# A change to a kernel

A Trainium2 kernel in raw Bass. Each change is traced through the code before it is run; then its result is given, and at the end why.

## The inputs

From the reference program:

~~~python
kernel_name = 'mk_sandwich_d1_jaxref_r4_7f2b18'
~~~

The reference program's inputs, by name, type and shape:

~~~text
L0_attn_x: float32 [16, 1024, 256]
L0_attn_w_qkv: float32 [256, 768]
L0_attn_w_proj: float32 [256, 256]
L0_ffn_W_base: float32 [256, 256]
L0_ffn_b_base: float32 [256]
L0_ffn_Wd1: float32 [8, 256, 64]
L0_ffn_bd1: float32 [8, 64]
L0_ffn_Wd2: float32 [8, 64, 256]
L0_ffn_bd2: float32 [8, 256]
L0_ffn_Wa_down: float32 [8, 256, 64]
L0_ffn_ba_down: float32 [8, 64]
L0_ffn_Wa_up: float32 [8, 64, 256]
L0_ffn_ba_up: float32 [8, 256]
~~~

## The kernel

This version passes the check below. Parts that the changes do not touch are left out, as marked.

~~~python
from contextlib import ExitStack
import concourse.bass as bass
from concourse import mybir
F32 = mybir.dt.float32
F16 = mybir.dt.float16
U32 = mybir.dt.uint32
ALU = mybir.AluOpType
ACT = mybir.ActivationFunctionType
AX = mybir.AxisListType
class Signal:
    def __init__(self, sem, per_batch, unit=1):
        self.sem, self.per_batch, self.unit = sem, per_batch, unit
    def at(self, batch, events):
        return (batch * self.per_batch + events) * self.unit
def first(batch):
    return isinstance(batch, int) and batch == 0
def sandwich_kernel(nc, x, w_qkv, w_proj, W_base, b_base, Wd1, bd1, Wd2, bd2, Wa_down, ba_down, Wa_up, ba_up, out):
    B, N, C = x.shape
    P = 128
    T = N // P
    KC = C // P
    HEADS, M = 16, 64
    D = C // HEADS
    PAIRS = HEADS // 2
    GROUP = N // M
    NE, _, HID = Wd1.shape
    EP = NE // 2
    EH = NE * HID
    HALF = N // 2
    EPS = 1e-5
    TINY = 1e-15
    FOLD = 128.0
# ... lines 33 to 41 stand in the diff
            return ctx.enter_context(nc.sbuf_tensor(name, shape, dt))
        def sig(name, per_batch, unit=1):
            return Signal(ctx.enter_context(nc.semaphore(name)), per_batch, unit)
        identf = sb("identf", [P, P])
        ident = sb("ident", [P, P], F16)
        onesf = sb("onesf", [P, HD2])
        sel32 = sb("sel32", [P, HD2])
# ... lines 49 to 58 left out
        score_scale = sb("score_scale", [P, 1])
# ... lines 60 to 62 left out
        hid_sc = sb("hid_sc", [P, 4])
# ... lines 64 to 70 left out
        R2 = sb("R2", [P, EP, GR])
# ... lines 72 to 77 left out
        xres = sb("xres", [P, T, C])
        yout = sb("yout", [P, T, C])
# ... lines 80 to 82 left out
        nmr = sb("nmr", [P, 4, T])
        vtmp = sb("vtmp", [P, 4, T])
# ... lines 85 to 90 stand in the diff
        ao = QS[:, :, :].rearrange("p a n -> p (a n)").bitcast(F32)[:, 0:T * C].rearrange("p (t c) -> p t c", t=T)
        KlB = sb("KlB", [P, PAIRS, P], F16)
        QlB = sb("QlB", [P, PAIRS, P], F16)
# ... lines 94 to 101 stand in the diff
        F3T = sb("F3T", [2 * PAIRS, P], F16)
        mx1 = sb("mx1", [P, T, HEADS])
        nm1 = sb("nm1", [P, T, PAIRS, 2])
# ... lines 105 to 110 stand in the diff
        X = sb("X", [P, PAIRS, XA])
        T1 = sb("T1", [P, PAIRS, XA])
        K2Tc = T1[:, :, :].rearrange("p a n -> p (a n)")[:, 0:PAIRS * M].rearrange("p (a m) -> p a m", a=PAIRS)
        G7 = sb("G7", [P, PAIRS, M])
        Bc = sb("Bc", [P, PAIRS, M])
        Wt = sb("Wt", [P, 2, P])
        u325 = sb("u325", [P, PAIRS, D])
        Z = sb("Z", [P, 3, PAIRS, D])
        Yblk = sb("Yblk", [P, PAIRS, HD2])
# ... lines 120 to 126 stand in the diff
        x2c = sb("x2c", [P, 2, T])
        x2col = sb("x2col", [P, 2])
# ... lines 129 to 131 left out
        dsel = sb("dsel", [P, 2, KC, HID], F16)
        usel = sb("usel", [HID + 1, C])
# ... lines 134 to 136 left out
        ringF = [ctx.enter_context(nc.psum_tensor(f"ringF{i}", [P, 512], F32)) for i in range(2)]
        NS = [ctx.enter_context(nc.psum_tensor(f"NS{i}", [P, 512], F32)) for i in range(2)]
        KV = ctx.enter_context(nc.psum_tensor("KV", [P, 512], F32))
# ... lines 140 to 158 left out
        freed = {kind: sig("freed_" + kind, n) for kind, n in kinds.items()}
# ... lines 160 to 185 left out
        s_apart = ctx.enter_context(nc.semaphore("apart"))
# ... lines 187 to 202 left out
        k2t_full = sig("k2t_full", 2)
        k2t_blk = sig("k2t_blk", 2)
        ct_full = sig("ct_full", 1)
        cb_full = sig("cb_full", 1)
        dm = sig("dm", 4)
# ... lines 208 to 210 left out
        f3T = sig("f3T", 1)
        fold3 = sig("fold3", 1, 16)
# ... lines 213 to 221 stand in the diff
        ns_x = sig("ns_x", 2 * 5)
        ns_g = sig("ns_g", 5)
# ... lines 224 to 228 left out
        xn2 = sig("xn2", T)
        x2hi = sig("x2hi", 2)
# ... lines 231 to 237 stand in the diff
        sel = sig("selected", 3)
        hid_done = sig("hid_done", 2)
# ... lines 240 to 242 left out
        wtmp = E[:, :, :].rearrange("p a n -> p (a n)")
        f_qkv = wtmp[:, 0:KC * 3 * C].rearrange("p (k n) -> p k n", k=KC)
# ... lines 245 to 262 left out
        f_bb = xres[HID:HID + 1, 4, :]
        fsel = yout[0:2 * PAIRS, 6, 0:PAIRS]
        hm4 = xres[:, 5, 0:8].rearrange("p (q j) -> p q j", j=2)
        N_LOADS = 2 + KC * 2 + 1 + 1 + 6
        block = ctx.enter_context(nc.Block())
# ... lines 268 to 274 stand in the diff
            return pool.affine_select(out=t, in_=t, compare_op=op, fill=fill, base=base, pattern=pattern,
                                      channel_multiplier=cm)
        @block.sync
        def _(sp):
# ... lines 279 to 299 left out
            sp.wait_ge(s_setp.sem, POOL_CONSTS)
# ... lines 301 to 305 left out
            def residual(b):
                if not first(b):
                    sp.wait_ge(y_done.sem, y_done.at(b - 1, 2))
                    sp.sem_inc(s_apart, 1)
                sp.dma_start(xres[:, :, :], tok(x[b, :, :])).then_inc(x_res.sem, 16)
            def store(b):
                sp.wait_ge(y_done.sem, y_done.at(b, 2))
                sp.sem_inc(s_apart, 1)
                sp.dma_start(tok(out[b, :, :]), yout[:, :, :]).then_inc(y_out.sem, 16)
            def transposes(b):
                if not first(b):
                    sp.wait_ge(full["pk"].sem, full["pk"].at(b - 1, 8))
                    sp.sem_inc(s_apart, 1)
                    sp.wait_ge(full["pv"].sem, full["pv"].at(b - 1, 4))
                    sp.sem_inc(s_apart, 1)
                for g in range(2):
                    sp.wait_ge(xlo.sem, xlo.at(b, g + 1))
                    sp.sem_inc(s_apart, 1)
                    sp.dma_start_transpose(xT[:, 4 * g:4 * g + 4, :, :, :].rearrange("p t a k n -> p (t a k) n"),
                                           xin16[:, 4 * g:4 * g + 4, :].rearrange("p t c -> p (t c)")).then_inc(xt_in.sem, 16)
            def transposes2(b):
                if b > 0:
                    sp.wait_ge(full["ff"].sem, full["ff"].at(b - 1, 4))
                    sp.sem_inc(s_apart, 1)
                for g in range(2):
                    sp.wait_ge(x2lo.sem, x2lo.at(b, g + 1))
                    sp.sem_inc(s_apart, 1)
                    sp.dma_start_transpose(x2T[:, 4 * g:4 * g + 4, :, :, :].rearrange("p t a k n -> p (t a k) n"),
                                           x16[:, 4 * g:4 * g + 4, :, :].rearrange("p t a c -> p (t a c)")).then_inc(x2t_in[g].sem, 16)
            def fold_rows3(b):
                sp.wait_ge(freed["f3"].sem, freed["f3"].at(b, 1))
                sp.sem_inc(s_apart, 1)
                sp.dma_start(QlB[96:96 + 2 * PAIRS, :, :], F3T[:, :].unsqueeze(1).to_broadcast([2 * PAIRS, PAIRS, P]))\
                    .then_inc(fold3.sem, 16)
            def body(b, more):
                if more:
                    sp.wait_ge(full["pl"].sem, full["pl"].at(b, 1))
                    sp.sem_inc(s_apart, 1)
                    sp.wait_ge(xt_in.sem, xt_in.at(b, 2))
                    sp.sem_inc(s_apart, 1)
                    sp.dma_start(xin[:, :, :], tok(x[b + 1, :, :])).then_inc(x_in.sem, 16)
                for j in range(4):
                    if j == 2:
                        if not first(b):
                            sp.wait_ge(x1_done.sem, x1_done.at(b - 1, 2))
                            sp.sem_inc(s_apart, 1)
# ... lines 352 to 354 left out
                    sp.sem_inc(s_apart, 1)
# ... lines 356 to 363 left out
                sp.sem_inc(s_apart, 1)
# ... lines 365 to 379 left out
        def _(pool):
            made = [0]
            def step(ins):
                made[0] += 1
                ins.then_inc(s_setp.sem, 1)
                pool.wait_ge(s_setp.sem, made[0])
# ... lines 386 to 403 left out
            def inverse_std(b, i, eps):
                pool.wait_ge(st_done[i].sem, st_done[i].at(b, 2 * T))
                pool.sem_inc(s_apart, 1)
                pool.tensor_scalar(vtmp[:, i, :], mv[:, i, :, 1], eps[:, 0:1], None, ALU.add).then_inc(rs_done[i].sem, 1)
                pool.wait_ge(rs_done[i].sem, rs_done[i].at(b, 1))
                pool.sem_inc(s_apart, 1)
                pool.tensor_tensor(rstd[:, i, :], vtmp[:, i, :], neg_half[:, :].to_broadcast([P, T]), ALU.pow).then_inc(rs_done[i].sem, 1)
                pool.wait_ge(rs_done[i].sem, rs_done[i].at(b, 2))
                pool.sem_inc(s_apart, 1)
                pool.tensor_tensor(vtmp[:, i, :], mv[:, i, :, 0], rstd[:, i, :], ALU.mult).then_inc(rs_done[i].sem, 1)
                pool.wait_ge(rs_done[i].sem, rs_done[i].at(b, 3))
                pool.sem_inc(s_apart, 1)
# ... lines 416 to 421 left out
                pool.sem_inc(s_apart, 1)
# ... lines 423 to 425 left out
            def norm1(b):
                inverse_std(b, 0, eps_ln)
                for g in range(2):
                    if g:
                        pool.wait_ge(xhi.sem, xhi.at(b, 1))
                        pool.sem_inc(s_apart, 1)
                        pool.wait_ge(xlo.sem, xlo.at(b, 1))
                        pool.sem_inc(s_apart, 1)
                    else:
                        if not first(b):
                            pool.wait_ge(xhi.sem, xhi.at(b - 1, 2))
                            pool.sem_inc(s_apart, 1)
# ... lines 438 to 441 left out
                    pool.sem_inc(s_apart, 1)
                    pool.tensor_tensor(xin16[:, g * G:(g + 1) * G, C:2 * C], xtmp[:, :, :],
                                       xin16[:, g * G:(g + 1) * G, 0:C], ALU.subtract).then_inc(xlo.sem, 1)
            def attn_residual(b):
                inverse_std(b, 1, eps_attn)
# ... lines 447 to 452 stand in the diff
                    pool.wait_ge(y_out.sem, y_out.at(b - 1, 1))
                    pool.sem_inc(s_apart, 1)
                for t in range(T):
                    affine_norm(yout[:, t, :], xres[:, t, :], 2, t).then_inc(xn2.sem, 1)
                for g in range(2):
                    pool.wait_ge(x2hi.sem, x2hi.at(b, g + 1))
                    pool.sem_inc(s_apart, 1)
                    pool.tensor_tensor(x16[:, g * G:(g + 1) * G, 1, :], yout[:, g * G:(g + 1) * G, :],
                                       x16[:, g * G:(g + 1) * G, 0, :], ALU.subtract).then_inc(x2lo.sem, 1)
            def ffn_residual(b):
                inverse_std(b, 3, eps_ffn)
                for t in range(T):
                    affine_norm(yout[:, t, :], yout[:, t, :], 3, t).then_inc(yn.sem, 1)
                for g in range(2):
                    pool.wait_ge(yn.sem, yn.at(b, (g + 1) * G))
                    pool.sem_inc(s_apart, 1)
                    pool.tensor_tensor(yout[:, g * G:(g + 1) * G, :], yout[:, g * G:(g + 1) * G, :],
                                       xres[:, g * G:(g + 1) * G, :], ALU.add).then_inc(y_done.sem, 1)
# ... lines 471 to 476 stand in the diff
                    ffn_residual(b - 1)
# ... lines 478 to 489 left out
            step(affine(pool, kf, ALU.not_equal, FOLD, 0, [[-4, PAIRS], [-1, 2], [0, M]], 1))
# ... lines 491 to 496 stand in the diff
            assert made[0] == POOL_CONSTS, made[0]
# ... lines 498 to 505 left out
        def _(act):
            A = nc.scalar.activation
            act.wait_ge(s_setp.sem, POOL_FOLD)
            A(KS[0:2 * PAIRS, :, :], fsel.unsqueeze(2).to_broadcast([2 * PAIRS, PAIRS, N]), ACT.Copy).then_inc(s_fold.sem, 1)
# ... lines 510 to 512 left out
            def halves1(b, groups):
                for g in groups:
                    act.wait_ge(xn1.sem, xn1.at(b, g + 1))
                    A(xin16[:, 4 * g:4 * g + 4, 0:C], xtmp[:, :, :], ACT.Copy).then_inc(xhi.sem, 1)
# ... lines 517 to 535 left out
            def landmark_stack(b):
                for k in range(2):
                    A(KlB[0:96, :, :].rearrange("p (g q) n -> p q g n", g=2)[:, 2 * k:2 * k + 2, :, :],
                      take(b, "lk", k)[0:96, :].rearrange("p (q g n) -> p q g n", q=2, g=2), ACT.Copy).then_inc(freed["lk"].sem, 1)
                A(KlC[0:96, :, :].rearrange("p (g q) m -> p q g m", g=2),
                  take(b, "lk", 2)[0:96, :].rearrange("p (q g m) -> p q g m", q=4, g=2), ACT.Copy).then_inc(freed["lk"].sem, 1)
                for k in range(2):
                    A(QlB[0:96, :, :].rearrange("p (g q) n -> p q g n", g=2)[:, 2 * k:2 * k + 2, :, :],
                      take(b, "lq", k)[0:96, :].rearrange("p (q g n) -> p q g n", q=2, g=2), ACT.Copy).then_inc(freed["lq"].sem, 1)
            def values(b, ks):
                for k in ks:
                    A(V[:, 2 * k:2 * k + 2, :, :], take(b, "pv", k)[:, :].rearrange("p (t a d) -> p t a d", t=2, a=PAIRS),
                      ACT.Copy).then_inc(freed["pv"].sem, 1)
            def kernel2_exp(b):
# ... lines 550 to 558 stand in the diff
            def fold_rows1(b):
                A(F1T, take(b, "f1", 0)[0:4 * PAIRS, :].bitcast(F16), ACT.Copy).then_inc(freed["f1"].sem, 1)
# ... lines 561 to 572 stand in the diff
            def ns_copy(b, k):
                for q in range(2):
                    act.wait_ge(ns_b.sem, ns_b.at(b, 2 * k + q + 1))
                    A(T1[:, 4 * q:4 * q + 4, :], NS[q][:, 0:4 * XA].rearrange("p (a n) -> p a n", a=4), ACT.Copy)\
# ... lines 577 to 581 left out
            def halves2(b, groups):
                if not first(b):
                    act.wait_ge(full["gr"].sem, full["gr"].at(b - 1, EP))
                for g in groups:
                    act.wait_ge(xn2.sem, xn2.at(b, 4 * g + 4))
                    A(x16[:, 4 * g:4 * g + 4, 0, :], yout[:, 4 * g:4 * g + 4, :], ACT.Copy).then_inc(x2hi.sem, 1)
            def sums2(b):
                A(xsum[:, :], take(b, "xs", 0)[:, 0:KC], ACT.Copy).then_inc(freed["xs"].sem, 1)
            def hidden(b, t):
                A(H[:, 0, t, :], take(b, "h", t)[:, :], ACT.Relu).then_inc(h_hi.sem, 1)
            def adapter(b):
                for k in range(2):
                    if k == 0:
                        act.wait_ge(sel.sem, sel.at(b, 3))
                    A(hid[0:HID, k * HALF:(k + 1) * HALF], take(b, "dn", k)[0:HID, :], ACT.Relu,
                      scale=scale_w[0:HID, 3:4], bias=bsel[:, 0:1]).then_inc(freed["dn"].sem, 1)
# ... lines 598 to 600 left out
            def body(b, more):
# ... lines 602 to 621 left out
                for k in range(16):
                    exp3(b, k)
                    if k == 6:
                        kernel2_transposed(b)
                    if ffn and k in (1, 3, 5, 7):
                        hidden(b - 1, 4 + k // 2)
                fold_rows1(b)
                for k in range(5):
                    ns_copy(b, k)
                    if ffn and k == 4:
                        adapter(b - 1)
# ... lines 633 to 664 left out
        def _(pe):
            MM = nc.tensor.matmul
            TR = nc.tensor.transpose
# ... lines 668 to 671 left out
            TR(NS[0][0:HID, 16:24], f_bd, identf[0:NE, 0:NE]).then_inc(s_setpe.sem, 1)
# ... lines 673 to 784 left out
            def halves(dst, left, right, p):
                for e in range(2):
                    r = slice(e * M, (e + 1) * M)
                    ins = MM(dst[r, :], left[r, p, :], right(r, e, p), start=True, stop=True)
                return ins
            def kernel2_transpose(b):
                pe.wait_ge(k2.sem, k2.at(b, 5))
                if not first(b):
# ... lines 793 to 807 stand in the diff
                    ins = halves(NS[0][:, p * M:(p + 1) * M], K2Tc, lambda r, e, p: K2Tc[r, p, :], p)
                ins.then_inc(a0_full.sem, 1)
# ... lines 810 to 836 left out
            def scores3(b, k):
# ... lines 838 to 840 left out
                ps = get(b, "s3", k)
                rows = 96 + 2 * PAIRS
                for j in range(GP):
                    p = g * GP + j
                    ins = MM(ps[:, j * P:(j + 1) * P], KS[0:rows, p, t * P:(t + 1) * P], QlB[0:rows, p, :], start=True, stop=True)
# ... lines 846 to 868 stand in the diff
                    pe.wait_ge(fold1.sem, fold1.at(b, 1))
                ps = get(b, "s1", k)
                done(MM(ps[:, :], KlB[:, p, :], QS[:, p, h * HALF:(h + 1) * HALF], start=True, stop=True), "s1")
# ... lines 872 to 878 stand in the diff
                        pe.wait_ge(ns_x.sem, ns_x.at(b, 2 * k - 1 + q))
                    for p in range(4 * q, 4 * q + 4):
                        ins = halves(NS[q][:, (p % 4) * XA:(p % 4 + 1) * XA], X[:, :, 0:M], lambda r, e, p: X[r, p, :], p)
# ... lines 882 to 904 left out
            def sum_exponentials(b, i):
                pe.wait_ge(freed["s1"].sem, freed["s1"].at(b, GP * (i + 1)))
# ... lines 907 to 930 left out
            def channel_sums(b):
                pe.wait_ge(x2hi.sem, x2hi.at(b, 2))
                pe.wait_ge(x2lo.sem, x2lo.at(b, 2))
# ... lines 934 to 942 left out
            def hidden(b, t):
# ... lines 944 to 947 left out
                for kc in range(KC):
                    for a, c in PASSES:
                        ins = MM(ps[:, :], x2T[:, t, a, kc, :], wd1[:, c, kc, :], start=n == 0, stop=n == 5)
                        n += 1
                done(ins, "h")
# ... lines 953 to 967 stand in the diff
            def losses(b):
# ... lines 969 to 971 left out
                MM(ps[0:1, 0:NE], onesf[:, 0:1], accx[:, :, :].rearrange("p q e -> p (q e)"), start=True, stop=False)
                for k in range(KC):
                    ins = MM(ps[0:1, 0:NE], xsum[:, k:k + 1], m2b2T[:, k, :], start=False, stop=k == KC - 1)
# ... lines 975 to 1002 left out
            def body(b, more):
                ffn_too = not first(b)
# ... lines 1005 to 1016 left out
                if ffn_too:
# ... lines 1018 to 1020 left out
                if ffn_too:
                    for t in (1, 2, 3):
                        hidden(b - 1, t)
# ... lines 1024 to 1031 stand in the diff
                        hidden(b - 1, 4 + k // 2)
                    if k == 10:
# ... lines 1034 to 1044 stand in the diff
                for k in range(5):
                    ns_first(b, k)
                    if ffn_too and k < 3:
                        gram(b - 1, k + 1, range(0, T // 2))
                    elif ffn_too and k == 3:
                        losses(b - 1)
                    elif ffn_too:
# ... lines 1052 to 1102 left out
        def _(dve):
            V_ = nc.vector
            made = [0]
            def step(ins):
                made[0] += 1
                ins.then_inc(s_set.sem, 1)
                dve.wait_ge(s_set.sem, made[0])
# ... lines 1110 to 1116 left out
            def aggregate(b, i):
                dve.wait_ge(st_done[i].sem, st_done[i].at(b, T))
                dve.sem_inc(s_apart, 1)
# ... lines 1120 to 1171 left out
            step(V_.tensor_tensor(wup[HID:HID + 1, :, :], wup[HID:HID + 1, :, :],
                                  f_bb.unsqueeze(1).to_broadcast([1, NE, C]), ALU.add))
            step(V_.tensor_scalar(wup[:, :, :], wup[:, :, :], inv_w[0:HID + 1, 2:3], None, ALU.mult))
            dve.wait_ge(s_setpe.sem, 4)
            dve.wait_ge(s_setp.sem, POOL_CONSTS)
            for e in range(2):
                rows = slice(e * HID, (e + 1) * HID)
# ... lines 1179 to 1184 stand in the diff
            step(ins)
            for q in range(EP):
                V_.tensor_scalar(R2[:, q, P:P + C], f_w2[:, q, :], hid_sc[:, 1:2], rcol[:, q:q + 1], ALU.mult, ALU.add)
            step(V_.tensor_scalar(b2sq[:, :], NS[1][0:1, 0:NE], float(N), None, ALU.mult))
# ... lines 1189 to 1195 left out
            def attn_residual(b):
                dve.wait_ge(x_res.sem, x_res.at(b, 1))
                for g in range(2):
                    rows = slice(g * T // 2, (g + 1) * T // 2)
                    dve.wait_ge(ao_done.sem, ao_done.at(b, (g + 1) * T // 2))
                    V_.tensor_tensor(xres[:, rows, :], xres[:, rows, :], ao[:, rows, :], ALU.add).then_inc(x1_done.sem, 1)
            def pooled(b):
                dve.wait_ge(xl_hi.sem, xl_hi.at(b, 1))
                V_.tensor_tensor(xlT[:, 1, :, :], take(b, "pl", 0)[:, 0:P].rearrange("p (k m) -> p k m", k=KC),
                                 xlT[:, 0, :, :], ALU.subtract).then_inc(freed["pl"].sem, 1)
            def staged(b, ks):
                for k in ks:
                    j, h = k // 2, k % 2
                    dve.wait_ge(pk_hi.sem, pk_hi.at(b, k + 1))
                    cols = slice(h * HALF, (h + 1) * HALF)
                    V_.tensor_tensor(stage[:, j % 2, 1, cols], bank("pk", k)[:, :], stage[:, j % 2, 0, cols],
                                     ALU.subtract).then_inc(freed["pk"].sem, 1)
            def landmarks(b):
                for n, kind in enumerate(("kl", "ql")):
# ... lines 1215 to 1218 left out
                    for h in range(2):
                        cols = slice(h * M, (h + 1) * M)
# ... lines 1221 to 1223 left out
            bcast = lambda v, n: v.unsqueeze(2).to_broadcast([v.shape[0], PAIRS, n])
            def kernel2_softmax(b):
                dve.wait_ge(s2_full.sem, s2_full.at(b, 1))
                s2 = NS[0][:, :].rearrange("p (a m) -> p a m", a=PAIRS)
                V_.reduce_max(st2[:, 0, :], s2, AX.X).then_inc(k2.sem, 1)
                dve.wait_ge(k2.sem, k2.at(b, 1))
                V_.tensor_tensor(K2c[:, :, :], s2, bcast(st2[:, 0, :], M), ALU.subtract).then_inc(k2.sem, 1)
            def kernel2_normalise(b):
                dve.wait_ge(k2e.sem, k2e.at(b, 1))
                V_.reduce_sum(st2[:, 1, :], K2c[:, :, :], AX.X).then_inc(k2.sem, 1)
                dve.wait_ge(k2.sem, k2.at(b, 3))
                V_.reciprocal(st2[:, 2, :], st2[:, 1, :]).then_inc(k2.sem, 1)
                dve.wait_ge(k2.sem, k2.at(b, 4))
                V_.tensor_tensor(K2c[:, :, :], K2c[:, :, :], bcast(st2[:, 2, :], M), ALU.mult).then_inc(k2.sem, 1)
            def denominator_sums(b):
                dve.wait_ge(k2t_blk.sem, k2t_blk.at(b, 2))
# ... lines 1240 to 1251 stand in the diff
                                 ALU.mult).then_inc(a0_done.sem, 1)
            def maxima3(b, k):
                V_.reduce_max(mx3[:, k // 2, k % 2:k % 2 + 1], take(b, "m3", k)[:, :], AX.X).then_inc(freed["m3"].sem, 1)
            def fold3_rows(b):
# ... lines 1256 to 1262 left out
                V_.tensor_tensor(F3[:, :, 1], nm3[:, 1, :], F3[:, :, 0], ALU.subtract).then_inc(m3_step.sem, 1)
# ... lines 1264 to 1267 left out
            def fold1_rows(b):
# ... lines 1269 to 1272 left out
                dve.wait_ge(m1_step.sem, m1_step.at(b, 1))
                F = flat(F1[:, :, :, :])
# ... lines 1275 to 1291 stand in the diff
                else:
                    dve.wait_ge(a0_done.sem, a0_done.at(b, 1))
                V_.scalar_tensor_tensor(out=G7[:, :, :], in0=X[:, :, 0:M], scalar=1.75,
                                        in1=eye_ns[:, :].unsqueeze(1).to_broadcast([P, PAIRS, M]),
                                        op0=ALU.mult, op1=ALU.subtract).then_inc(ns_g.sem, 1)
            def thin_start(b):
                dve.wait_ge(ns_x.sem, ns_x.at(b, 10))
                V_.tensor_scalar(u325[:, :, :], X[:, :, M:XA], 3.25, None, ALU.mult).then_inc(u_done.sem, 1)
            def ns_b_blocks(b, k):
                dve.wait_ge(ns_g.sem, ns_g.at(b, k + 1))
                for q in range(2):
                    dve.wait_ge(ns_full.sem, ns_full.at(b, 4 * k + q + 1))
                    ps = NS[q][:, 0:4 * XA].rearrange("p (a n) -> p a n", a=4)
                    V_.scalar_tensor_tensor(out=Bc[:, 4 * q:4 * q + 4, :], in0=ps[:, :, 0:M], scalar=-0.25,
                                            in1=G7[:, 4 * q:4 * q + 4, :], op0=ALU.mult, op1=ALU.add).then_inc(ns_b.sem, 1)
            def ns_update(b, k):
                for q in range(2):
                    dve.wait_ge(ns_full.sem, ns_full.at(b, 4 * k + q + 3))
                    ps = NS[q][:, 0:4 * XA].rearrange("p (a n) -> p a n", a=4)
                    V_.scalar_tensor_tensor(out=X[:, 4 * q:4 * q + 4, :], in0=X[:, 4 * q:4 * q + 4, :], scalar=3.25,
                                            in1=ps, op0=ALU.mult, op1=ALU.add).then_inc(ns_x.sem, 1)
            def thin(b, i):
                dve.wait_ge(th_full.sem, th_full.at(b, i + 1))
                ps = NS[i % 2][:, 0:PAIRS * D].rearrange("p (a d) -> p a d", a=PAIRS)
                if i < 2:
                    V_.scalar_tensor_tensor(out=Z[:, i, :, :], in0=X[:, :, M:XA], scalar=(7.0, 15.0)[i], in1=ps,
                                            op0=ALU.mult, op1=ALU.subtract).then_inc(th_done.sem, 1)
                elif i == 2:
                    dve.wait_ge(u_done.sem, u_done.at(b, 1))
                    V_.scalar_tensor_tensor(out=Z[:, 2, :, :], in0=ps, scalar=-0.25, in1=u325[:, :, :],
                                            op0=ALU.mult, op1=ALU.add).then_inc(th_done.sem, 1)
# ... lines 1323 to 1326 left out
            def invert_sums(b, i, part):
                cols = slice((i // 2) * HALF + part * HALF // 2, (i // 2) * HALF + (part + 1) * HALF // 2)
# ... lines 1329 to 1336 left out
                V_.tensor_tensor(half, half, take(b, "sv", i)[:, :], ALU.mult).then_inc(freed["sv"].sem, 1)
            def hidden(b, t):
# ... lines 1339 to 1345 stand in the diff
                dve.wait_ge(x2s.sem, x2s.at(b, 1))
                V_.tensor_tensor(x2c[:, 1, :], x2c[:, 0, :], rstd[:, 2, :], ALU.mult).then_inc(x2s.sem, 1)
                dve.wait_ge(x2s.sem, x2s.at(b, 2))
                V_.reduce_sum(x2col[:, 0:1], x2c[:, 1, :], AX.X).then_inc(x2s.sem, 1)
                dve.wait_ge(x2s.sem, x2s.at(b, 3))
                V_.tensor_scalar(x2col[:, 1:2], x2col[:, 0:1], float(C), None, ALU.mult).then_inc(x2s.sem, 1)
            def gram(b, q):
                if q == 0:
                    if not first(b):
                        dve.wait_ge(freed["gr"].sem, freed["gr"].at(b - 1, EP))
                else:
                    dve.wait_ge(freed["gr"].sem, freed["gr"].at(b, q))
                V_.tensor_tensor_reduce(out=take(b, "gr", q)[:, 0:GR], in0=bank("gr", q)[:, 0:GR], in1=R2[:, q, :], scale=1.0, scalar=0.0,
                                        op0=ALU.mult, op1=ALU.add, accum_out=acc[:, q:q + 1]).then_inc(freed["gr"].sem, 1)
            def losses(b):
                dve.wait_ge(freed["gr"].sem, freed["gr"].at(b, EP))
# ... lines 1362 to 1365 left out
            def route(b):
                V_.scalar_tensor_tensor(out=negl[:, :], in0=take(b, "ls", 0)[0:1, 0:NE], scalar=-1.0, in1=b2sq[:, :],
                                        op0=ALU.mult, op1=ALU.subtract).then_inc(freed["ls"].sem, 1)
                dve.wait_ge(freed["ls"].sem, freed["ls"].at(b, 1))
                dve.sem_inc(s_apart, 1)
                V_.max(top8[:, :], negl[:, :]).then_inc(rt.sem, 1)
                dve.wait_ge(rt.sem, rt.at(b, 1))
                dve.sem_inc(s_apart, 1)
                V_.max_index(idx8[:, :], top8[:, :], negl[:, :]).then_inc(rt.sem, 1)
                dve.wait_ge(rt.sem, rt.at(b, 2))
                dve.sem_inc(s_apart, 1)
# ... lines 1377 to 1381 left out
            def body(b, more):
# ... lines 1383 to 1400 left out
                for k in range(16):
# ... lines 1402 to 1417 left out
                        denominator_maxima(b)
                    if k == 13:
# ... lines 1420 to 1427 stand in the diff
                    if ffn and k == 0:
                        gram(b - 1, 0)
                    ns_update(b, k)
                    if k < 4:
                        ns_linear(b, k + 1)
                        if ffn and k < 3:
                            gram(b - 1, k + 1)
# ... lines 1435 to 1498 left out
~~~

## The check

Each version is built for the chip and then run in the instruction-level simulator with its race detector on. The run must end, and the outputs must be finite and agree with the reference within bounds. A version can fail by a data race, a semaphore race, a deadlock, NaN or inf, wrong values, a read of memory that it has not written, or a refusal by the build. The simulator fills memory that was never written with NaN and refuses most reads of bytes that still belong to an earlier tile.

## Change 1, to the kernel above

~~~diff
--- before.py
+++ after.py
@@ -33,9 +33,11 @@
     XA = M + D
     HD2 = 2 * D
     GP = P // HD2
-    GR = P + C
+    GR = P + C + P
     ESLOTS = 8
     SHIFT = 1.0
+    VW = 2 * HD2 + 1
+    DM = 272
     ctx = ExitStack()
     with ctx:
         def sb(name, shape, dt=F32):
@@ -85,6 +87,7 @@
         xT = sb("xT", [P, T, 2, KC, P], F16)
         xlT = sb("xlT", [P, 2, KC, M], F16)
         stage = sb("stage", [P, 2, 2, N], F16)
+        E16 = yout[:, :, :].bitcast(F16).rearrange("p t c -> p (t c)").rearrange("p (s h n) -> p s h n", s=4, h=2)
         svT = stage[:, :, :, :].rearrange("p a b n -> p (a b n)").bitcast(F32).rearrange("p (k n) -> p k n", k=KC)
         QS = sb("QS", [P, PAIRS, N], F16)
         KS = sb("KS", [P, PAIRS, N], F16)
@@ -94,8 +97,9 @@
         KlC = sb("KlC", [P, PAIRS, M], F16)
         LB = sb("LB", [P, 2, 2, 2, P], F16)
         LC = sb("LC", [P, 2, 2, M], F16)
-        V = sb("V", [P, T, PAIRS, HD2])
+        V16 = sb("V16", [P, T, PAIRS, 2 * HD2 + 2], F16)
         E = sb("E", [P, ESLOTS, HALF])
+        V = E[:, 4:8, :].rearrange("p k n -> p (k n)").rearrange("p (t a d) -> p t a d", t=T, a=PAIRS)
         mx3 = sb("mx3", [P, PAIRS, 2])
         nm3 = sb("nm3", [P, 2, PAIRS])
         F3 = sb("F3", [P, PAIRS, 2], F16)
@@ -105,6 +109,9 @@
         F1 = sb("F1", [P, T, PAIRS, 4], F16)
         F1T = LB[0:4 * PAIRS, :, :, :, :].rearrange("p a b g n -> p (a b g n)")
         st2 = sb("st2", [P, 4, PAIRS])
+        rden = sb("rden", [P, PAIRS])
+        vsum = sb("vsum", [P, PAIRS, D])
+        kvs = sb("kvs", [P, PAIRS, VW])
         K2c = sb("K2c", [P, PAIRS, M])
         dmax = sb("dmax", [PAIRS, 2])
         cinv = sb("cinv", [P, PAIRS])
@@ -120,7 +127,7 @@
         dmaxb = Wt[0:PAIRS, 0, :].rearrange("p (j m) -> p j m", j=2)
         x16 = sb("x16", [P, T, 2, C], F16)
         x2T = sb("x2T", [P, T, 2, KC, P], F16)
-        H = sb("H", [P, 3, T, EH], F16)
+        H = sb("H", [P, 2, T, EH], F16)
         xsum = sb("xsum", [P, KC])
         acc = sb("acc", [P, EP])
         accx = sb("accx", [P, EP, 2])
@@ -213,9 +220,11 @@
         m1_step = sig("m1_step", 3)
         f1T = sig("f1T", 1)
         fold1 = sig("fold1", 1, 16)
+        v16 = sig("v16", 6)
+        e_hi = sig("e_hi", 4)
+        e_lo = sig("e_lo", 2 * T)
         kv_full = sig("kv_full", 2 * T)
-        w_done = sig("w_done", 3)
-        wt_full = sig("wt_full", 1)
+        w_done = sig("w_done", 4)
         ns_full = sig("ns_full", 4 * 5)
         ns_b = sig("ns_b", 2 * 5)
         ns_t = sig("ns_t", 2 * 5)
@@ -231,7 +240,6 @@
         x2lo = sig("x2lo", 2)
         x2t_in = [sig(f"x2_transposed{g}", 1, 16) for g in range(2)]
         h_hi = sig("h_hi", T)
-        h2 = sig("h2", T)
         x2s = sig("x2s", 4)
         ax = sig("ax", 1)
         rt = sig("route", 2)
@@ -268,7 +276,7 @@
         POOL_EARLY = 14
         POOL_REDUCED = 15
         POOL_FOLD = 18
-        POOL_CONSTS = 34
+        POOL_CONSTS = 35
         DVE_BIAS = 12
         DVE_SETUP = 32
         def affine(pool, t, op, fill, base, pattern, cm):
@@ -447,6 +455,30 @@
                 for t in range(T):
                     ins = affine_norm(ao[:, t, :], ao[:, t, :], 1, t)
                     ins.then_inc(ao_done.sem, 1)
+            def values16(b):
+                for k in range(4):
+                    rows = slice(2 * k, 2 * k + 2)
+                    pool.wait_ge(freed["pv"].sem, freed["pv"].at(b, k + 1))
+                    pool.sem_inc(s_apart, 1)
+                    if k == 0 and not first(b):
+                        pool.wait_ge(kv_full.sem, kv_full.at(b - 1, 2 * T))
+                        pool.sem_inc(s_apart, 1)
+                    pool.tensor_copy(V16[:, rows, :, HD2:2 * HD2], V[:, rows, :, :]).then_inc(v16.sem, 1)
+                for g in range(2):
+                    rows = slice(4 * g, 4 * g + 4)
+                    pool.wait_ge(v16.sem, v16.at(b, 4 + g))
+                    pool.sem_inc(s_apart, 1)
+                    pool.tensor_tensor(V16[:, rows, :, 0:HD2], V[:, rows, :, :], V16[:, rows, :, HD2:2 * HD2],
+                                       ALU.subtract).then_inc(v16.sem, 1)
+            def exponentials_lo(b):
+                for k in range(16):
+                    if k % 4 == 1:
+                        pool.wait_ge(e_hi.sem, e_hi.at(b, k // 4 + 1))
+                    else:
+                        pool.wait_ge(freed["s3"].sem, freed["s3"].at(b, k + 1))
+                    pool.sem_inc(s_apart, 1)
+                    pool.tensor_tensor(E16[:, k % 4, 1, :], E[:, k % ESLOTS, :], E16[:, k % 4, 0, :], ALU.subtract)\
+                        .then_inc(e_lo.sem, 1)
             def norm2(b):
                 inverse_std(b, 2, eps_ln)
                 if not first(b):
@@ -471,6 +503,8 @@
             def body(b, more):
                 if not first(b):
                     norm2(b - 1)
+                values16(b)
+                exponentials_lo(b)
                 if more:
                     norm1(b + 1)
                 if not first(b):
@@ -491,6 +525,7 @@
             step(affine(pool, kf, ALU.not_equal, FOLD, -2, [[-4, PAIRS], [-1, 2], [0, M]], 1))
             step(pool.memset(R2[:, :, :], 0.0))
             step(pool.memset(hid[64:65, :], 1.0))
+            step(pool.memset(V16[:, :, :, 2 * HD2:2 * HD2 + 2], 1.0))
             step(pool.memset(sel32[:, :], 0.0))
             step(pool.memset(sel32[0:M, 0:D], 1.0))
             step(pool.memset(sel32[M:P, D:HD2], 1.0))
@@ -550,9 +585,9 @@
                 act.wait_ge(k2.sem, k2.at(b, 2))
                 A(K2c[:, :, :], K2c[:, :, :], ACT.Exp, scale=score_scale[:, 0:1]).then_inc(k2e.sem, 1)
             def kernel2_transposed(b):
+                act.wait_ge(k2t_full.sem, k2t_full.at(b, 2))
                 for q in range(2):
-                    act.wait_ge(k2t_full.sem, k2t_full.at(b, q + 1))
-                    A(K2Tc[:, 4 * q:4 * q + 4, :], NS[1 - q][:, 0:4 * M].rearrange("p (a m) -> p a m", a=4), ACT.Copy)\
+                    A(K2Tc[:, 4 * q:4 * q + 4, :], NS[0][:, 4 * M * q:4 * M * (q + 1)].rearrange("p (a m) -> p a m", a=4), ACT.Copy)\
                         .then_inc(k2t_blk.sem, 1)
             def fold_rows3(b):
                 A(F3T[:, :], take(b, "f3", 0)[0:2 * PAIRS, :].bitcast(F16)[:, 0:P], ACT.Copy).then_inc(freed["f3"].sem, 1)
@@ -561,12 +596,20 @@
             def exp3(b, k):
                 ps = take(b, "s3", k)
                 if k >= ESLOTS:
-                    act.wait_ge(kv_full.sem, kv_full.at(b, k - ESLOTS + 1))
+                    act.wait_ge(e_lo.sem, e_lo.at(b, k - ESLOTS + 1))
+                elif k == 4:
+                    act.wait_ge(v16.sem, v16.at(b, 6))
+                if k % 4 != 1:
+                    if k >= 4:
+                        act.wait_ge(kv_full.sem, kv_full.at(b, k - 4 + 1))
+                    elif k == 0 and not first(b):
+                        act.wait_ge(x2lo.sem, x2lo.at(b - 1, 2))
+                    A(E16[:, k % 4, 0, :], ps[:, :], ACT.Exp, scale=score_scale[:, 0:1])
                 A(E[:, k % ESLOTS, :], ps[:, :], ACT.Exp, scale=score_scale[:, 0:1]).then_inc(freed["s3"].sem, 1)
             def exp1(b, k):
                 ps = take(b, "s1", k)
                 if k == 0:
-                    act.wait_ge(kv_full.sem, kv_full.at(b, 2 * T))
+                    act.wait_ge(e_lo.sem, e_lo.at(b, 2 * T))
                 if k >= ESLOTS:
                     act.wait_ge(full["sv"].sem, full["sv"].at(b, (k - ESLOTS) // GP + 1))
                 A(E[:, k % ESLOTS, :], ps[:, :], ACT.Exp, scale=score_scale[:, 0:1]).then_inc(freed["s1"].sem, 1)
@@ -793,15 +836,15 @@
                     pe.wait_ge(th_done.sem, th_done.at(b - 1, 4))
                 for q in range(2):
                     for i in range(4):
-                        ins = halves(NS[1 - q][:, i * M:(i + 1) * M], K2c,
+                        ins = halves(NS[0][:, (4 * q + i) * M:(4 * q + i + 1) * M], K2c,
                                      lambda r, e, p: identf[r, e * M:(e + 1) * M], 4 * q + i)
                     ins.then_inc(k2t_full.sem, 1)
             def denominator_rows(b):
                 pe.wait_ge(dm.sem, dm.at(b, 1))
-                TR(NS[1][0:PAIRS, 0:P], st2[:, 3, :], identf[:, :]).then_inc(ct_full.sem, 1)
+                TR(KV[0:PAIRS, DM:DM + P], st2[:, 3, :], identf[:, :]).then_inc(ct_full.sem, 1)
             def first_iterate(b):
                 pe.wait_ge(dm.sem, dm.at(b, 3))
-                MM(NS[1][:, 256:256 + PAIRS], Wt[0:PAIRS, 0, :], identf[0:PAIRS, 0:PAIRS],
+                MM(KV[:, DM + P:DM + P + PAIRS], Wt[0:PAIRS, 0, :], identf[0:PAIRS, 0:PAIRS],
                    start=True, stop=True).then_inc(cb_full.sem, 1)
                 pe.wait_ge(k2t_blk.sem, k2t_blk.at(b, 2))
                 for p in range(PAIRS):
@@ -846,23 +889,20 @@
                 done(ins, "s3")
             def sum_values(b, k):
                 g, t = k // T, k % T
-                pe.wait_ge(freed["s3"].sem, freed["s3"].at(b, k + 1))
+                pe.wait_ge(e_lo.sem, e_lo.at(b, k + 1))
                 if k == 0:
-                    pe.wait_ge(freed["pv"].sem, freed["pv"].at(b, 4))
+                    pe.wait_ge(v16.sem, v16.at(b, 6))
                     if not first(b):
-                        pe.wait_ge(w_done.sem, w_done.at(b - 1, 3))
-                for i in range(2):
-                    for j in range(GP):
-                        p = g * GP + j
-                        ins = MM(KV[32 * j:32 * j + 32, (2 * g + i) * P:(2 * g + i + 1) * P], onesf[:, :] if i else V[:, t, p, :],
-                                 E[:, k % ESLOTS, j * P:(j + 1) * P], start=t == 0 and i == 0, stop=t == T - 1,
-                                 skip_group_check=True)
+                        pe.wait_ge(w_done.sem, w_done.at(b - 1, 4))
+                acc_bank = (KV, NS[1])[g]
+                for j in range(GP):
+                    p = g * GP + j
+                    cols = slice(j * P, (j + 1) * P)
+                    MM(acc_bank[:, j * VW:(j + 1) * VW], E16[:, k % 4, 0, cols], V16[:, t, p, 0:VW], start=t == 0 and j == 0,
+                       stop=False, skip_group_check=True)
+                    ins = MM(acc_bank[:, j * VW + HD2:(j + 1) * VW], E16[:, k % 4, 1, cols], V16[:, t, p, HD2:VW], start=False,
+                             stop=t == T - 1, skip_group_check=True)
                 ins.then_inc(kv_full.sem, 1)
-            def values_transpose(b):
-                pe.wait_ge(w_done.sem, w_done.at(b, 2))
-                for g in range(2):
-                    ins = TR(KV[:, g * P:(g + 1) * P], Wt[:, g, :], identf[:, :])
-                ins.then_inc(wt_full.sem, 1)
             def scores1(b, k):
                 p, h = k % PAIRS, k // PAIRS
                 if k == 0:
@@ -872,7 +912,7 @@
             def ns_first(b, k):
                 if k == 0:
                     pe.wait_ge(a0_done.sem, a0_done.at(b, 1))
-                    pe.wait_ge(w_done.sem, w_done.at(b, 3))
+                    pe.wait_ge(w_done.sem, w_done.at(b, 4))
                     pe.wait_ge(dm.sem, dm.at(b, 4))
                 for q in range(2):
                     if k:
@@ -953,15 +993,14 @@
             def gram(b, q, tiles):
                 if q == 0 and 0 in tiles:
                     pe.wait_ge(freed["h"].sem, freed["h"].at(b, T))
-                    pe.wait_ge(h2.sem, h2.at(b, T))
                 ps = get(b, "gr", q) if 0 in tiles else bank("gr", q)
                 own = slice(q * P, (q + 1) * P)
                 for t in tiles:
                     first, last = t == 0, t == T - 1
                     for i, (a, dst, src) in enumerate((
                             (0, ps[:, 0:P], H[:, 0, t, own]),
-                            (0, ps[:, P:GR], x16[:, t, 0, :]), (0, ps[:, P:GR], x16[:, t, 1, :]),
-                            (1, ps[:, 0:P], H[:, 2, t, own]), (1, ps[:, P:GR], x16[:, t, 0, :]))):
+                            (0, ps[:, P:P + C], x16[:, t, 0, :]), (0, ps[:, P:P + C], x16[:, t, 1, :]),
+                            (1, ps[:, P + C:GR], H[:, 0, t, own]), (1, ps[:, P:P + C], x16[:, t, 0, :]))):
                         ins = MM(dst, H[:, a, t, own], src, start=first and i == 0, stop=last and i >= 3, skip_group_check=True)
                 if T - 1 in tiles:
                     done(ins, "gr")
@@ -1024,8 +1063,8 @@
                 for k in range(16):
                     maxima1(b, k)
                     scores3(b, k)
-                    if k >= 2:
-                        sum_values(b, k - 2)
+                    if k >= 3:
+                        sum_values(b, k - 3)
                     if k == 6:
                         kernel2_transpose(b)
                     if ffn_too and k in (1, 3, 5, 7):
@@ -1034,11 +1073,11 @@
                         denominator_rows(b)
                     if k == 12:
                         first_iterate(b)
+                sum_values(b, 13)
+                if ffn_too:
+                    gram(b - 1, 0, range(0, T // 2))
                 for k in range(14, 16):
                     sum_values(b, k)
-                if ffn_too:
-                    gram(b - 1, 0, range(0, T // 2))
-                values_transpose(b)
                 fold1_transpose(b)
                 if ffn_too:
                     gram(b - 1, 0, range(T // 2, T))
@@ -1179,6 +1218,9 @@
                 V_.tensor_scalar(R2[rows, :, e * HID:(e + 1) * HID],
                                  ringF[0][rows, :].rearrange("p (q n) -> p q n", q=EP)[:, :, e * HID:(e + 1) * HID],
                                  hid_sc[rows, 0:1], None, ALU.mult)
+                V_.tensor_scalar(R2[rows, :, P + C + e * HID:P + C + (e + 1) * HID],
+                                 ringF[0][rows, :].rearrange("p (q n) -> p q n", q=EP)[:, :, e * HID:(e + 1) * HID],
+                                 hid_sc[rows, 0:1], 2.0, ALU.mult, ALU.mult)
                 for q in range(EP):
                     ins = V_.tensor_scalar(rcol[rows, q:q + 1], ringF[1][rows, q * NE + 2 * q + e:q * NE + 2 * q + e + 1],
                                            hid_sc[rows, 2:3], 1.0 / (C * SHIFT), ALU.mult, ALU.mult)
@@ -1240,12 +1282,13 @@
                 V_.reduce_sum(st2[:, 3, :], K2Tc[:, :, :], AX.X).then_inc(dm.sem, 1)
             def denominator_maxima(b):
                 dve.wait_ge(ct_full.sem, ct_full.at(b, 1))
-                V_.reduce_max(dmax[:, :], NS[1][0:PAIRS, 0:P].rearrange("p (a m) -> p a m", a=2), AX.X).then_inc(dm.sem, 1)
+                values_take(b, 0)
+                V_.reduce_max(dmax[:, :], KV[0:PAIRS, DM:DM + P].rearrange("p (a m) -> p a m", a=2), AX.X).then_inc(dm.sem, 1)
                 dve.wait_ge(dm.sem, dm.at(b, 2))
                 V_.tensor_copy(dmaxb, dmax[:, :].unsqueeze(2).to_broadcast([PAIRS, 2, M])).then_inc(dm.sem, 1)
             def first_iterate(b):
                 dve.wait_ge(cb_full.sem, cb_full.at(b, 1))
-                V_.reciprocal(cinv[:, :], NS[1][:, 256:256 + PAIRS]).then_inc(dm.sem, 1)
+                V_.reciprocal(cinv[:, :], KV[:, DM + P:DM + P + PAIRS]).then_inc(dm.sem, 1)
                 dve.wait_ge(dm.sem, dm.at(b, 4))
                 dve.wait_ge(a0_full.sem, a0_full.at(b, 1))
                 V_.tensor_tensor(X[:, :, 0:M], NS[0][:, :].rearrange("p (a m) -> p a m", a=PAIRS), bcast(cinv[:, :], M),
@@ -1275,17 +1318,24 @@
                 V_.tensor_copy(F[:, :, 0:2], flat(nm1[:, :, :, :])).then_inc(m1_step.sem, 1)
                 dve.wait_ge(m1_step.sem, m1_step.at(b, 2))
                 V_.tensor_tensor(F[:, :, 2:4], flat(nm1[:, :, :, :]), F[:, :, 0:2], ALU.subtract).then_inc(m1_step.sem, 1)
-            def values_normalise(b):
-                dve.wait_ge(kv_full.sem, kv_full.at(b, 2 * T))
-                kv = KV[:, :].rearrange("p (g i n) -> p g i n", g=2, i=2)
-                V_.reciprocal(Wt[:, :, :], kv[:, :, 1, :]).then_inc(w_done.sem, 1)
-                dve.wait_ge(w_done.sem, w_done.at(b, 1))
-                V_.tensor_tensor(Wt[:, :, :], Wt[:, :, :], kv[:, :, 0, :], ALU.mult).then_inc(w_done.sem, 1)
+            def exponentials_hi(b, k):
+                dve.wait_ge(freed["s3"].sem, freed["s3"].at(b, k + 1))
+                if k >= 4:
+                    dve.wait_ge(kv_full.sem, kv_full.at(b, k - 4 + 1))
+                V_.tensor_copy(E16[:, k % 4, 0, :], E[:, k % ESLOTS, :]).then_inc(e_hi.sem, 1)
+            def values_take(b, g):
+                dve.wait_ge(kv_full.sem, kv_full.at(b, T * (g + 1)))
+                V_.tensor_copy(kvs[:, 4 * g:4 * g + 4, :], (KV, NS[1])[g][:, 0:GP * VW].rearrange("p (a n) -> p a n", a=GP))                    .then_inc(w_done.sem, 1)
             def values_place(b):
-                dve.wait_ge(wt_full.sem, wt_full.at(b, 1))
-                kv = KV[:, 0:2 * P].rearrange("p (a h d) -> p a h d", a=PAIRS, h=2)
-                V_.tensor_copy(X[0:M, :, M:XA], kv[0:M, :, 0, :])
-                V_.tensor_copy(X[M:P, :, M:XA], kv[M:P, :, 1, :]).then_inc(w_done.sem, 1)
+                dve.wait_ge(w_done.sem, w_done.at(b, 2))
+                V_.reciprocal(rden[:, :], kvs[:, :, 2 * HD2])
+                for e in range(2):
+                    rows = slice(e * M, (e + 1) * M)
+                    ins = V_.tensor_tensor(vsum[rows, :, :], kvs[rows, :, e * D:(e + 1) * D],
+                                           kvs[rows, :, HD2 + e * D:HD2 + (e + 1) * D], ALU.add)
+                ins.then_inc(w_done.sem, 1)
+                dve.wait_ge(w_done.sem, w_done.at(b, 3))
+                V_.tensor_tensor(X[:, :, M:XA], vsum[:, :, :], bcast(rden[:, :], D), ALU.mult).then_inc(w_done.sem, 1)
             def ns_linear(b, k):
                 if k:
                     dve.wait_ge(ns_x.sem, ns_x.at(b, 2 * k))
@@ -1339,7 +1389,6 @@
                 dve.wait_ge(h_hi.sem, h_hi.at(b, t + 1))
                 V_.scalar_tensor_tensor(out=H[:, 1, t, :], in0=bank("h", t)[:, :], scalar=0.0, in1=H[:, 0, t, :],
                                         op0=ALU.max, op1=ALU.subtract).then_inc(freed["h"].sem, 1)
-                V_.tensor_scalar(H[:, 2, t, :], H[:, 0, t, :], 2.0, None, ALU.mult).then_inc(h2.sem, 1)
             def sum_of_squares(b):
                 dve.wait_ge(rs_done[2].sem, rs_done[2].at(b, 2))
                 V_.tensor_tensor(x2c[:, 0, :], mv[:, 2, :, 1], rstd[:, 2, :], ALU.mult).then_inc(x2s.sem, 1)
@@ -1420,8 +1469,10 @@
                         first_iterate(b)
                     if k == 14:
                         ns_linear(b, 0)
-                values_normalise(b)
+                    if k % 4 == 3:
+                        exponentials_hi(b, k - 2)
                 fold1_rows(b)
+                values_take(b, 1)
                 values_place(b)
                 for k in range(5):
                     ns_b_blocks(b, k)
~~~

### Trace

1. Hunks in order.
 - Constants: `GR = P + C + P`, `VW = 2 * HD2 + 1`, `DM = 272`.
 - `E16` becomes a view of `yout`, `V` a view of `E[:, 4:8, :]`; `V16`, `rden`, `vsum`, `kvs` are new; `H` goes from 3 planes to 2.
 - Semaphores: `v16` 6, `e_hi` 4, `e_lo` 2T, `w_done` 4; `wt_full` and `h2` go. `POOL_CONSTS` is 35.
 - Pool: `values16` and `exponentials_lo` before `norm1`, plus a memset of `V16`.
 - ACT: `kernel2_transposed` reads only `NS[0]`; `exp3` also writes `E16`; `exp1` waits on `e_lo`.
 - PE: kernel-2 transposes in `NS[0]`; denominator work in `KV`; `sum_values` over `KV` and `NS[1]`, one trip later; `gram` uses a third column region; half of one `gram` moves.
 - DVE: extra `R2` columns, `exponentials_hi`, `values_take`, new `values_place`, no H doubling.

2. Shapes. The old `KV[32 * j:...]` with `V[:, t, p, :]` gives HD2=32, so D=16, C=256, KC=2, GP=4, PAIRS=8. E has 8 slots, k runs to 16 = 2T, so T=8 and HALF=512. `V` needs 8·8·32=2048 floats and `E[4:8]` has 4·512=2048. `yout` has 2048 floats, or 4096 fp16, equal to 4·2·512. Four blocks of VW=65 end at 260, below DM=272; DM+P+PAIRS is 408, inside 512. GR is 512, exactly one 2 KiB bank.

3. Space. With P-column halves HID is 64. The printed setup and EP give V16 8448 bytes, kvs 2080, vsum 512, rden 32 and R2 +512·EP, against V −8192 and H −16·EH = −2048·EP. The net is 2880−1536·EP, negative for EP of 2 or more.

4. Setup. One new `step` takes 34 to 35. The memset sits after `kf`, near the end of the list, so the earlier thresholds are not obviously moved. Ones land at columns 64:66; `V16[..., 64]` is read by PE after `v16.at(b, 6)`, whose increments come from Pool after `step` waited for the memset. The new R2 columns 384:512 are zeroed whole, then the two diagonal blocks get `hid_sc` times 2.0. That restores the factor dropped with `H[:, 2]`. A pointer scalar and an immediate together are already used in `rcol`.

5. V inside E. Does exp3 overwrite V too early? k=0..3 write slots 0..3. At k=4 `act.wait_ge(v16.sem, v16.at(b, 6))`, and the six increments (4 copies, 2 subtracts) are the last reads of V. Does `values(b)` overwrite E slots still read by sum_exponentials(b-1)? ACT takes `pv` only after PE filled it, and matmuls complete in program order; the PE body order for `pv` is left out, as are the setup views of `wtmp` past column 1536. Nothing printed contradicts the order.

6. V16 lifetime. Pool's first copy waits `kv_full.at(b - 1, 2 * T)`, after the last PE read. Each copy waits `freed["pv"]` k+1; the subtracts wait v16 4 and then 5, so the copies are complete.

7. E16, trips k=0,1,4,5,15. ACT writes `E16[0,0]` at k=0, then E with the increment; ScalarE is FIFO, and Pool waits `freed["s3"]` 1 before reading both. At k=1 ACT writes only E; DVE in its trip 3 waits s3 ≥ 2, copies and makes e_hi 1, for which Pool waits. At k=4 ACT waits kv_full 1, so PE finished slot 0; Pool's later write of the lo half is covered through s3. At k=5 DVE waits kv_full 2, and Pool inherits this through e_hi. DVE covers k=1,5,9,13, which is 4 increments; Pool makes 16. At k=15 ACT waits kv_full 12.

8. E slots. exp3(8) waits e_lo 1; exp3(9) waits e_lo 2, which follows e_hi 1, hence both readers of slot 1. exp1(0) waits e_lo 16. PE no longer reads E in `sum_values`, and its wait `e_lo.at(b, k + 1)` carries ACT's, DVE's and Pool's writes.

9. yout shared with the norms. Could E16(b) destroy x2n of b-1? ACT at k=0 waits `x2lo.at(b - 1, 2)`, which follows norm2's writes, halves2's reads (x2hi) and Pool's own reads. DVE's first copy follows ACT k=0 through s3 ≥ 2. The FFN output that `ffn_residual` reads comes from matmuls after `adapter(b - 1)` at ns k=4, so after the last sum_values on PE. norm2(b-1) waits for the store of b-2. `norm2(0)` has no such wait, but its statistics descend from attention outputs, after kv_full 16. `fsel` in yout is read by ACT itself during the setup, and that read's `s_fold` increment is waited for, through SP and PE, before ACT's first `exp3`.

10. Deadlock over the delayed queue? PE trip k runs sum_values(k-3). sum_values(1), trip 4, needs e_hi 1 from DVE trip 3. sum_values(5), trip 8, needs DVE trip 7, which needs s3 ≥ 6 and kv_full 2. sum_values(9), trip 12, needs DVE trip 11. sum_values(13), after the loop, needs DVE trip 15 with s3 ≥ 14 and kv_full 10. Each was issued earlier. exp3(7) needs kv_full 4, from PE trip 6. Pool's `norm1(b + 1)` now stands behind `exponentials_lo(b)`: would ACT wait for xn1(b+1) before exp3? The printed exp3 loop has no `halves1`; ACT lines 602 to 621 are left out, so this stays unsettled.

11. KV bank. In trip 10, sum_values(7) precedes `denominator_rows`, so group 0 is complete before the transpose clears written-bits. DVE waits ct_full and kv_full 8, copies KV and takes the maxima; PE's next write to KV waits dm 3, behind both reads. The reciprocal waits cb_full. The next batch's sum_values(0) waits `w_done.at(b - 1, 4)`. No PE write overlaps a DVE read.

12. NS banks. `kernel2_transpose` fills 8·64=512 columns of NS[0]; ACT waits k2t_full 2, so no read meets the second half's writes. `first_iterate` on PE waits k2t_blk 2. NS[1] gets sum_values(8) in trip 11; the earlier thin reads are closed by `th_done.at(b - 1, 4)` in trip 6. ns_first waits w_done 4.

13. Written-bits. In `sum_values` only t=0, j=0 starts, over all 128 partitions; blocks j=1..3 overwrite at clear bits. The second matmul adds Elo·(Vhi, 1) at columns 32:65, 33 wide on both sides. In `gram` the first matmul clears the bank, so columns 384:512 start by overwriting. Columns 0:32 and the gram's 0:P never get stop; last_mm has no observable effect by the Trainium skill's PSUM page, and `skip_group_check=True` is set.

14. `values_place`. w_done runs take 1, take 2, sum 3, product 4. The sum picks lo `e*D` and hi `32+e*D` on rows e·64, which matches the pair layout. Is rden stale in the last multiply? Its reciprocal carries no increment, but two tensor_tensor ops follow and the second's completion is waited for. The Vector page warns of back-to-back reads, and says that one intervening op or the semaphore removes the staleness. Both are present.

15. `gram(b - 1, 0)` before sum_values(14) needs freed h 8. The last `hidden` is PE trip 7, and DVE needs nothing from sum_values(14) for it. Its bank kind stays in the same get order, since sum_values makes no `get`.

16. No fault was found in the printed lines. The riskiest access is E16 inside yout, closed by `act.wait_ge(x2lo.sem, x2lo.at(b - 1, 2))` and the kv_full waits. The residual risk is the omitted place of `halves1` and of the setup views. The forecast is a pass.

Verdict before the run: it passes the check (chance of passing: 77 in 100).

### Result

The version passed the check. It also gave the right result on a Trainium2 chip.

## Why change 1 passed

A near version failed with a data race:

~~~text
PsumBankConflict: PSUM bank conflict (core 0): Activation READ(NS0) and the earlier PE WRITE(NS0) both use PSUM bank 5, partitions 0-31, and nothing orders them: the earlier instruction is PE instruction #366 and engine Activation is only synchronized with PE instructions through #359.
Prior Instruction I-8670 :  PE Matmult out=[dt.float32@NS0_set+448:[[512, 64], [1, 64]]] in=[dt.float32@identf_set:[[128, 64], [1, 64]], dt.float32@K2c_set+448:[[512, 64], [1, 64]]] start_tensor_calc=True stop_tensor_calc=True tile_size=(64, 64) tile_position=(0, 0) 
[cut]
~~~

From that version to this one (the hunks that bear on the fault; 9 others are left out):

~~~diff
--- before.py
+++ after.py
@@ -587,6 +586,6 @@
                 A(K2c[:, :, :], K2c[:, :, :], ACT.Exp, scale=score_scale[:, 0:1]).then_inc(k2e.sem, 1)
             def kernel2_transposed(b):
+                act.wait_ge(k2t_full.sem, k2t_full.at(b, 2))
                 for q in range(2):
-                    act.wait_ge(k2t_full.sem, k2t_full.at(b, q + 1))
                     A(K2Tc[:, 4 * q:4 * q + 4, :], NS[0][:, 4 * M * q:4 * M * (q + 1)].rearrange("p (a m) -> p a m", a=4), ACT.Copy)\
                         .then_inc(k2t_blk.sem, 1)
~~~

The easiest place to break is the bank shared by both halves of the kernel-2 transposes. PE now writes all of them into `NS[0]`: with M = 64, q=0 fills columns 0:256 and q=1 fills 256:512, one 2 KiB bank. ACT then copies the halves out. The line that keeps this right is `act.wait_ge(k2t_full.sem, k2t_full.at(b, 2))` before the loop, so no ACT read starts until the last transpose matmul is complete.

The near version waited `k2t_full.at(b, q + 1)` inside the loop. Its first copy could read columns 0:256 while PE still wrote the others. The message names the pair: Activation READ(NS0) against PE #366, which writes `NS0_set+448`, block 7 of q=1. ACT was synchronized only through #359. Each half issues 4·2 = 8 matmuls, so #359 fits the end of q=0, and #366 is the e=0 matmul of the last pair.

The rule is on the PSUM page and in the message: two engines may not use one bank and quadrant at once, even at disjoint columns. The page measured such collisions on the chip as an error with mostly wrong read data; no chip run of the near version is shown. The nine other hunks between the two versions are not printed; the message names only this pair of accesses.

The trace in hindsight. The forecast was right. Step 12 decided it: "ACT waits k2t_full 2, so no read meets the second half's writes" is exactly what the near version lacked. Step 16 ranked E16 inside `yout` as riskiest instead; that was a ranking, and its waits do hold. Steps 5 and 10 left open the order around `pv`, the setup views of `wtmp`, and where `halves1` stands for ACT. Those rested on left-out lines; the simulator pass settles that they cause no race or deadlock there, and the correct chip output is a separate observation.

To carry over. When a change moves two halves of a result from separate PSUM banks into one bank and quadrant, check that the reader on another engine waits for the last write there, not only for its own columns, or that the later writes wait for its read.
